# Kernel tail: last token group's output matmuls split and started early, last chunk finished and stored in halves, constant loads moved to the scalar queue

A Trainium2 kernel in raw Bass for eight cores, reviewed for correctness before it was run.

## The reference

~~~python
import numpy as np
import jax
import jax.numpy as jnp
def _softmax(x, axis=-1):
    return jax.nn.softmax(x, axis=axis)
def _gelu(x):
    return jax.nn.gelu(x, approximate=True)
def _silu(x):
    return jax.nn.silu(x)
def _sigmoid(x):
    return jax.nn.sigmoid(x)
def _layernorm(x, axis=-1, eps=1e-5):
    m = jnp.mean(x, axis=axis, keepdims=True)
    v = jnp.var(x, axis=axis, keepdims=True)
    return (x - m) / jnp.sqrt(v + eps)
def _scatter_add(tgt, idx, src, axis=0):
    return tgt.at[idx].add(src)
def _segment_sum(src, seg, n):
    return jax.ops.segment_sum(src, seg, n)
kernel_name = 'mk_seq_preln_d1_jaxref_4096_4e7b45'
def setup_inputs(seed: int = 0):
    np.random.seed(seed)
    _w = jnp.asarray
    def _L0_attn_setup():
        import jax, jax.numpy as jnp
        import numpy as np
        N_STATE = 64
        SEQ_L = 4096
        BATCH, HCH = (16, 512)
        DT_MIN, DT_MAX = (0.001, 0.1)
        def _make_DPLR_HiPPO(N):
            P = np.sqrt(1 + 2 * np.arange(N))
            A = P[:, None] * P[None, :]
            A = np.tril(A) - np.diag(np.arange(N))
            nhippo = -A
            p = 0.5 * np.sqrt(2 * np.arange(1, N + 1) + 1.0)
            q = 2 * p
            S = nhippo + p[:, None] * q[None, :]
            Lambda, V = np.linalg.eig(S)
            Vc = V.conj().T
            p_t = Vc @ p
            q_t = Vc @ q.conj()
            return (Lambda, p_t, q_t, Vc)
        def _ri(z):
            return np.stack([z.real, z.imag], axis=-1).astype(np.float32)
        def _cplx(x_ri):
            return x_ri[..., 0] + 1j * x_ri[..., 1]
        def _s4_kernel(Lambda, p, q, B, Ct, step, L):
            Omega = jnp.exp(-2j * jnp.pi * (jnp.arange(L) / L))
            g = 2.0 / step * ((1.0 - Omega) / (1.0 + Omega))
            c = 2.0 / (1.0 + Omega)
            denom = g[:, None] - Lambda[None, :]
            cauchy = lambda v: (v[None, :] / denom).sum(-1)
            k00 = cauchy(Ct.conj() * B)
            k01 = cauchy(Ct.conj() * p)
            k10 = cauchy(q.conj() * B)
            k11 = cauchy(q.conj() * p)
            at_roots = c * (k00 - k01 * (1.0 / (1.0 + k11)) * k10)
            return jnp.fft.ifft(at_roots, L).real
        key = jax.random.key(seed)
        k_u, k_ct, k_b, k_d, k_ls = jax.random.split(key, 5)
        Lambda, p, q, Vc = _make_DPLR_HiPPO(N_STATE)
        u = jax.random.normal(k_u, (BATCH, HCH, SEQ_L), dtype=jnp.float32)
        Ct_ri = jax.random.normal(k_ct, (1, N_STATE, 2), dtype=jnp.float32) / np.sqrt(N_STATE)
        Bp = jax.random.normal(k_b, (N_STATE, 1), dtype=jnp.float32) / np.sqrt(N_STATE)
        D = jax.random.uniform(k_d, (1,), dtype=jnp.float32)
        log_step = jax.random.uniform(k_ls, (1,), dtype=jnp.float32, minval=np.log(DT_MIN), maxval=np.log(DT_MAX))
        return {'u': u, 'Lambda_ri': jnp.asarray(_ri(Lambda)), 'p_ri': jnp.asarray(_ri(p)), 'q_ri': jnp.asarray(_ri(q)), 'Vc_ri': jnp.asarray(_ri(Vc)), 'Ct_ri': Ct_ri, 'Bp': Bp, 'D': D, 'log_step': log_step}
    _L0_attn_in = _L0_attn_setup()
    def _L0_ffn_setup():
        import jax, jax.numpy as jnp
        import numpy as np
        BATCH, SEQ, D = (2, 2048, 4096)
        K, TOPK, RANK = (64, 16, 16)
        ALPHA = 32.0
        SCALING = ALPHA / RANK
        key = jax.random.key(seed)
        k1, k2, k3, k4 = jax.random.split(key, 4)
        x = jax.random.normal(k1, (BATCH, SEQ, D), dtype=jnp.float32)
        A = jax.random.normal(k2, (K, RANK, D), dtype=jnp.float32) * 0.02
        B = jax.random.normal(k3, (K, D, RANK), dtype=jnp.float32) * 0.02
        Wr = jax.random.normal(k4, (K, D), dtype=jnp.float32) * 0.02
        return {'x': x, 'A': A, 'B': B, 'Wr': Wr}
    _L0_ffn_in = _L0_ffn_setup()
    _d = {
        "L0_attn_u": _L0_attn_in["u"],
        "L0_attn_Lambda_ri": _L0_attn_in["Lambda_ri"],
        "L0_attn_p_ri": _L0_attn_in["p_ri"],
        "L0_attn_q_ri": _L0_attn_in["q_ri"],
        "L0_attn_Vc_ri": _L0_attn_in["Vc_ri"],
        "L0_attn_Ct_ri": _L0_attn_in["Ct_ri"],
        "L0_attn_Bp": _L0_attn_in["Bp"],
        "L0_attn_D": _L0_attn_in["D"],
        "L0_attn_log_step": _L0_attn_in["log_step"],
        "L0_ffn_A": _L0_ffn_in["A"],
        "L0_ffn_B": _L0_ffn_in["B"],
        "L0_ffn_Wr": _L0_ffn_in["Wr"],
    }
    _x0 = _d["L0_attn_u"]
    _d["L0_attn_u"] = jax.random.normal(jax.random.fold_in(jax.random.key(seed), 1), (2, 8192, 4096), dtype=_x0.dtype)
    del _x0
    return _d
def reference(L0_attn_u, L0_attn_Lambda_ri, L0_attn_p_ri, L0_attn_q_ri, L0_attn_Vc_ri, L0_attn_Ct_ri, L0_attn_Bp, L0_attn_D, L0_attn_log_step, L0_ffn_A, L0_ffn_B, L0_ffn_Wr):
    def _L0_attn_ref(u, Lambda_ri, p_ri, q_ri, Vc_ri, Ct_ri, Bp, D, log_step):
        import jax, jax.numpy as jnp
        import numpy as np
        N_STATE = 64
        SEQ_L = 4096
        BATCH, HCH = (16, 512)
        DT_MIN, DT_MAX = (0.001, 0.1)
        def _make_DPLR_HiPPO(N):
            P = np.sqrt(1 + 2 * np.arange(N))
            A = P[:, None] * P[None, :]
            A = np.tril(A) - np.diag(np.arange(N))
            nhippo = -A
            p = 0.5 * np.sqrt(2 * np.arange(1, N + 1) + 1.0)
            q = 2 * p
            S = nhippo + p[:, None] * q[None, :]
            Lambda, V = np.linalg.eig(S)
            Vc = V.conj().T
            p_t = Vc @ p
            q_t = Vc @ q.conj()
            return (Lambda, p_t, q_t, Vc)
        def _ri(z):
            return np.stack([z.real, z.imag], axis=-1).astype(np.float32)
        def _cplx(x_ri):
            return x_ri[..., 0] + 1j * x_ri[..., 1]
        def _s4_kernel(Lambda, p, q, B, Ct, step, L):
            Omega = jnp.exp(-2j * jnp.pi * (jnp.arange(L) / L))
            g = 2.0 / step * ((1.0 - Omega) / (1.0 + Omega))
            c = 2.0 / (1.0 + Omega)
            denom = g[:, None] - Lambda[None, :]
            cauchy = lambda v: (v[None, :] / denom).sum(-1)
            k00 = cauchy(Ct.conj() * B)
            k01 = cauchy(Ct.conj() * p)
            k10 = cauchy(q.conj() * B)
            k11 = cauchy(q.conj() * p)
            at_roots = c * (k00 - k01 * (1.0 / (1.0 + k11)) * k10)
            return jnp.fft.ifft(at_roots, L).real
        L = u.shape[-1]
        Lambda = _cplx(Lambda_ri)
        p = _cplx(p_ri)
        q = _cplx(q_ri)
        Vc = _cplx(Vc_ri)
        Ct = _cplx(Ct_ri).reshape(-1)
        B = (Vc @ Bp.astype(Vc.dtype)).reshape(-1)
        step = jnp.exp(log_step)[0]
        K = _s4_kernel(Lambda, p, q, B, Ct, step, L).astype(u.dtype)
        n = 2 * L
        y = jnp.fft.irfft(jnp.fft.rfft(u, n=n) * jnp.fft.rfft(K, n=n), n=n)[..., :L]
        return y + D[0] * u
    def _L0_ffn_ref(x, A, B, Wr):
        import jax, jax.numpy as jnp
        import numpy as np
        BATCH, SEQ, D = (2, 2048, 4096)
        K, TOPK, RANK = (64, 16, 16)
        ALPHA = 32.0
        SCALING = ALPHA / RANK
        prefix = x.shape[:-1]
        xf = x.reshape(-1, x.shape[-1])
        N = xf.shape[0]
        scores = xf @ Wr.T
        top_vals, top_idx = jax.lax.top_k(scores, TOPK)
        gates = jax.nn.softmax(top_vals, axis=-1)
        G = jnp.zeros((N, K), xf.dtype).at[jnp.arange(N)[:, None], top_idx].set(gates)
        h = jnp.einsum('nd,krd->nkr', xf, A)
        out = jnp.einsum('nkr,kdr->nd', h * G[:, :, None], B)
        return (out * SCALING).reshape(*prefix, -1)
    x = L0_attn_u
    x = x + _L0_attn_ref(_layernorm(x, axis=-1), L0_attn_Lambda_ri, L0_attn_p_ri, L0_attn_q_ri, L0_attn_Vc_ri, L0_attn_Ct_ri, L0_attn_Bp, L0_attn_D, L0_attn_log_step)
    x = x + _L0_ffn_ref(_layernorm(x, axis=-1), L0_ffn_A, L0_ffn_B, L0_ffn_Wr)
    return x
~~~

## The kernel before

This version passed the check below.

Parts that the change does not touch are left out, as marked.

~~~python
import numpy as np
import ml_dtypes
import concourse.bass as bass
import concourse.mybir as mybir
from concourse.bass_utils import run_bass_kernel_spmd
F32 = mybir.dt.float32
BF16 = mybir.dt.bfloat16
AF = mybir.ActivationFunctionType
ALU = mybir.AluOpType
AX = mybir.AxisListType.X
NTOK = 2048
DM = 4096
NG = 8
GT = 256
NC = 16
NCK = NG * NC
NDB = 32
XW = 322
R = 21
NST = 3
NST2 = 5
NLD = 8
NSTO = 16
NP2 = [0] + [11] * (NG - 1)
FILL = 4
LAG = [9] + [2] * (NG - 1)
EPS = 1e-5
BF = ml_dtypes.bfloat16
SCRATCH = 2048
def build_nc():
    nc = bass.Bass("TRN2", target_bir_lowering=False, dynamic_dma_scratch_size=SCRATCH)
    u_in = nc.dram_tensor("u_in", [NCK, 128, 512], F32, kind="ExternalInput")
    u_tok = nc.dram_tensor("u_tok", [NTOK, DM], F32, kind="ExternalInput")
    at_in = nc.dram_tensor("at_in", [16, 128, 2048], F32, kind="ExternalInput")
    bt_in = nc.dram_tensor("bt_in", [16, 128, 2048], F32, kind="ExternalInput")
    wrt_in = nc.dram_tensor("wrt_in", [128, NDB * 66], F32, kind="ExternalInput")
    pcol_in = nc.dram_tensor("pcol_in", [128, 21], F32, kind="ExternalInput")
    vcb_in = nc.dram_tensor("vcb_in", [64, 129], F32, kind="ExternalInput")
    cst_in = nc.dram_tensor("cst_in", [128, 341], F32, kind="ExternalInput")
    identf_in = nc.dram_tensor("identf_in", [128, 128], F32, kind="ExternalInput")
    identb_in = nc.dram_tensor("identb_in", [128, 128], BF16, kind="ExternalInput")
    y_out = nc.dram_tensor("y_out", [NCK, 128, 512], F32, kind="ExternalOutput")
# ... lines 43 to 51 left out
    BT_OFF = off[0]
    Bt_sb = alloc("Bt_sb", [128, NDB * 1024], BF16)
    X1B = alloc("X1B", [128, NDB * XW], BF16)
    xnr = alloc("xnr", [128, 4 * 512], BF16)
# ... lines 56 to 59 left out
    HT = alloc("HT", [128, 8 * GT], BF16)
    MbRb = alloc("MbRb", [128, 512], F32)
    state = alloc("state", [128, 2 * GT], BF16)
    cm_T = alloc("cm_T", [128, 256], BF16)
    cm_ET = alloc("cm_ET", [128, 256], BF16)
    cm_O1T = alloc("cm_O1T", [128, 256], BF16)
    cm_MtT = alloc("cm_MtT", [128, 128], BF16)
    identf = alloc("identf", [128, 128], F32)
    identb = alloc("identb", [128, 128], BF16)
    onesf = alloc("onesf", [128, 128], F32)
    onesb = alloc("onesb", [128, 128], BF16)
# ... lines 71 to 92 left out
    XX = ph0("XX", [128, 128], F32)
# ... lines 94 to 99 left out
    Dg1 = ph0("Dg1", [128, 128], F32)
    cst = ph0("cst", [128, 341], F32)
    pcol = ph0("pcol", [128, 21], F32)
    pc = ph0("pc", [128, 21], F32)
    vcb = ph0("vcb", [64, 129], F32)
    wk = ph0("wk", [128, 48], F32)
    LT = ph0("LT", [2, 128], F32)
    RT = ph0("RT", [2, 128], F32)
    lvl = ph0("lvl", [128, 192], F32)
    VL = ph0("VL", [128, 768], F32)
# ... lines 110 to 115 left out
    B = [nc.alloc_psum_tensor(f"B{k}", [128, 512], F32) for k in range(8)]
    sem = nc.alloc_semaphore
    ld0, wrd = sem("ld0"), sem("wrd")
    atd = [sem(f"at{k}") for k in range(8)]
    btd = [sem(f"bt{k}") for k in range(8)]
    ldx = [sem(f"ldx{k}") for k in range(NLD)]
    sty = [sem(f"sty{k}") for k in range(NSTO)]
    tkd = [sem(f"tk{k}") for k in range(NST)]
    tk2 = [sem(f"tk2_{k}") for k in range(NST2)]
    sv, sa, st_ = sem("setup_v"), sem("setup_a"), sem("setup_t")
    g_vl = sem("g_vl")
    tk0 = [sem(f"tk0_{k}") for k in range(4)]
    tk1 = [sem(f"tk1_{k}") for k in range(4)]
    x_tr, x_ev = sem("x_transposed"), sem("x_evicted")
    n_gp, n_tr, n_ev = sem("xn_normalised"), sem("xn_transposed"), sem("xn_evicted")
    v_bn, l1 = sem("v_bn"), sem("ln1_chain")
    g_xn, t_st, s_st, t_cv, v_x1, s_x1 = sem("g_xn"), sem("t_st"), sem("s_st"), sem("t_cv"), sem("v_x1"), sem("s_x1")
    t_h, t_sc, gv, ga = sem("t_h"), sem("t_sc"), sem("gate_v"), sem("gate_a")
    v_hs, v_hp, t_tr, s_ht = sem("v_hs"), sem("v_hp"), sem("t_tr"), sem("s_ht")
    t_o, v_y = sem("t_o"), sem("v_y")
    s_wr, t_a1, v_a1 = sem("s_wr"), sem("t_a1"), sem("v_a1")
    IDF = identf.ap()
    JJ, LMASK, SGN = cst.ap()[:, 0:128], cst.ap()[:, 128:320], cst.ap()[:, 320:341]
    S = [t.ap() for t in Sch]
    T = [t.ap() for t in Tch]
    def wc(i, w=1):
        return wk.ap()[:, i:i + w]
    def pcc(i, w=1):
        return pc.ap()[:, i:i + w]
    ISTEP, STEP, BV = wc(0), wc(1), wc(2)
    TS = ["bv", "rt", "sum", "lt", "S0", "T0", "bh"]
    for k in range(1, 18):
        TS += [f"S{k}"] if k <= 15 else []
        TS += [f"T{k}"] if k <= 16 else []
        TS += [f"V{k - 1}", f"U{k - 1}"] if k <= 8 else []
        TS += ["U8"] if k == 9 else []
        TS += ["et"] if k == 10 else []
        TS += [f"X{k - 13}"] if k >= 13 else []
    TS += ["u", "levels", "t1", "l64", "l32"]
    TN = {n: i + 1 for i, n in enumerate(TS)}
    AS = ["istep", "step", "ch", "bv", "rt"]
# ... lines 157 to 163 left out
    AN = {n: i + 1 for i, n in enumerate(AS)}
    VN = {}
    def slot(n):
        return ring.ap()[:, (n % R) * 512:(n % R + 1) * 512]
    def xn(n, b):
        if n < NC:
            return XN0.ap()[:, n * 512 + b * GT:n * 512 + (b + 1) * GT]
        return xnr.ap()[:, (n % 4) * 512 + b * GT:(n % 4) * 512 + (b + 1) * GT]
    def x1b_tile(d, t):
        return X1B.ap()[:, d * XW + 194 * t:d * XW + 194 * t + 128]
# ... lines 174 to 195 left out
    def x_unit(j):
        t, p = j // 8, j % 8
        src = TOK0.ap()[:, 4096 * (p // 4) + 2048 * t + 512 * (p % 4):][:, 0:512]
        return src, bass.AP(ring, 1024 * p + 128 * t, [[R * 512, 128], [512, 2], [GT, 2], [1, 128]])
    def xn_unit(j):
        t, p = j % 2, j // 2
        src = TOK0.ap()[:, 4096 * (p // 4) + 2048 * t + 512 * (p % 4):][:, 0:512]
        return (src, x1b_chunk(j),
                B[3].ap().bitcast(BF16)[:, 0:512],
                bass.AP(XN0, 1024 * p + 128 * t, [[NC * 512, 128], [512, 2], [GT, 2], [1, 128]]))
    def tok_place(q):
        k = q % 16 % NST2 if q < 48 else q % NST
        if k == 3:
            return hs.ap()[:, :]
        if k == 4:
            return hp.ap().bitcast(F32)[:, :]
        return tokst.ap()[:, 512 * k:512 * (k + 1)]
    def bt_home(q):
        return (q + 4) % 8
    def cv_bank(n):
        return 2 + n % NC if n >= NC and n % NC in (2, 3) else n % 2
    def out_bank(n):
        return 4 + (n + 2) % 4
    def conv_after(g, i):
        return [i - LAG[g]] if i - LAG[g] >= FILL else []
    def conv_left(g):
        return range(NC - LAG[g - 1], NC)
    MV3 = mv.ap().rearrange("p (t k) -> p t k", k=4)
    MEAN = [mv.ap()[:, 4 * t:4 * t + 1] for t in range(2)]
    LNV2, RSTD2 = MV3[:, :, 2:3], MV3[:, :, 3:4]
    RSTD = [mv.ap()[:, 4 * t + 3:4 * t + 4] for t in range(2)]
    def halves(ap):
        return ap.rearrange("p (b j) -> p b j", b=2)
    MEANB = MbRb.ap()[:, 0:GT].unsqueeze(1).broadcast_to([128, 2, GT])
    RSTDB = MbRb.ap()[:, GT:2 * GT].unsqueeze(1).broadcast_to([128, 2, GT])
    def gc(k, w=2):
        return gcol.ap()[:, 2 * k:2 * k + w]
    NMR = gcol.ap()[:, 20:22]
    SSQ, NM2, MSQ, NVAR, LNG, R2, NB, Z, RZ = [gc(k) for k in range(9)]
    EPSC = gcol.ap()[:, 30:31]
    def g1(c2, t):
        return c2[:, t:t + 1]
    def vector_stat(v, q):
# ... lines 239 to 248 left out
        else:
            v.wait_ge(tkd[q % NST], 16 * ((q - 48) // NST + 1))
            src = tok_place(q)
        if q >= 16 and q % 16 == 0:
            v.wait_ge(l1, l1n(q // 16 - 1, 2))
        v.bn_stats(bns.ap()[:, 48 * t + 6 * p:48 * t + 6 * (p + 1)], src).then_inc(v_bn, 1)
# ... lines 255 to 267 left out
    def vector_diag(v, g):
# ... lines 269 to 272 left out
        for t in range(2):
            v.tensor_scalar(hs.ap()[:, 128 * t:128 * (t + 1)], IDF, MEAN[t], None, ALU.mult).then_inc(l1, 1)
        for t in range(2):
            v.tensor_scalar(hs.ap()[:, 256 + 128 * t:256 + 128 * (t + 1)], IDF, RSTD[t], None,
                            ALU.mult).then_inc(l1, 1)
    def vector_setup(v):
# ... lines 279 to 309 left out
        TL, LL = wc(38, 2), wc(40, 2)
# ... lines 311 to 314 left out
        done(v.memset(cm_T.ap(), 0.0), "zero")
        v.wait_ge(ld0, 80)
        tt(pc.ap(), pcol.ap(), SGN, ALU.mult)
        tt(LI2, pcc(1), pcc(1), ALU.mult)
# ... lines 319 to 328 left out
        ts(T4, pcc(6, 4), D0i, ALU.mult)
        stt(DP4, pcc(2, 4), D0r, T4, ALU.mult, ALU.add)
        ts(C4, ISTEP, 4.0, ALU.mult)
        ts(NC4, ISTEP, -4.0, ALU.mult)
        ts(S1, D0r, C4, ALU.mult, None, -1.0, ALU.add)
        ts(S2, D0i, C4, ALU.mult)
        v.wait_ge(st_, TN["sum"])
        ts(AA, bank(3, 0, 1), 1.0, ALU.add)
        cp(SGI, bank(3, 1, 2))
        tt(SI2, SGI, SGI, ALU.mult)
        stt(N2, AA, AA, SI2, ALU.mult, ALU.add)
        rec(RR, N2)
        tt(R4, RR, NC4, ALU.mult)
        tt(SGR, AA, R4, ALU.mult)
        stt(SGI, SGI, -1.0, R4, ALU.mult, ALU.mult)
        ts(TL, DP4[:, 2:4], SGI, ALU.mult)
        stt(LL, DP4[:, 0:2], SGR, TL, ALU.mult, ALU.add, "L")
        ts(Dg0.ap(), IDF, S1, ALU.mult)
        ts(Dg1.ap(), JJ, S2, ALU.mult)
        vector_stat(v, 0)
        v.wait_ge(st_, TN["lt"])
        cp(LT.ap(), B[4].ap()[0:2, 0:128], "lt")
        tt(Dgs.ap(), Dg0.ap(), Dg1.ap(), ALU.add)
        tt(Dgt.ap(), Dg0.ap(), Dg1.ap(), ALU.subtract)
        vector_stat(v, 1)
        v.wait_ge(st_, TN["S0"])
        tt(S[0], bank(0, 0, 128), Dgs.ap(), ALU.add, "S0")
        v.wait_ge(st_, TN["T0"])
        tt(T[0], bank(1, 0, 128), Dgt.ap(), ALU.add, "T0")
        v.wait_ge(sa, AN["bv"])
        ts(HSTEP, STEP, 0.5, ALU.mult)
        cp(XX.ap(), IDF, "XX")
        v.wait_ge(st_, TN["bh"])
        stt(Vp.ap()[:, 255:256], bank(5, 1, 2), BV, HSTEP, ALU.add, ALU.mult, "bh")
        for k in range(1, 18):
            if k <= 15:
# ... lines 365 to 373 left out
            if k >= 13:
                v.wait_ge(st_, TN[f"X{k - 13}"])
                tt(XX.ap(), XX.ap(), bank(4, 0, 128), ALU.add, f"X{k - 13}")
            if k >= 12:
                vector_xn_unit(v, k - 12)
# ... lines 379 to 381 left out
        done(v.reduce_sum(cblk.ap(), lvl.ap().rearrange("p (m c) -> p c m", c=32), axis=AX))
        stt(cblk.ap(), LMASK[:, 0:32], pcc(20), cblk.ap(), ALU.mult, ALU.add)
        own()
        for b in range(4):
            i = v.tensor_copy(cm_T.ap()[32 * b:32 * (b + 1), 32 * b:32 * (b + 1)], cblk.ap()[32 * b:32 * (b + 1), :])
        done(i, "consts")
        vector_xn_unit(v, 6)
    def vector_colsums(v):
        v.wait_ge(t_a1, 1)
        v.tensor_copy(A1b.ap()[:, 0:512], bank(6)).then_inc(v_a1, 1)
        v.tensor_copy(A1b.ap()[:, 512:1024], bank(7)).then_inc(v_a1, 1)
    def vector_wsum(v):
        v.wait_ge(t_a1, 2)
        v.tensor_copy(W1b.ap()[:, :], bank(6, 0, 64)).then_inc(v_a1, 1)
    def vector_x1(v, n):
        v.wait_ge(t_cv, n + 1)
        if n < NC:
            wait_x(v, n)
        v.tensor_tensor(slot(n), slot(n), bank(cv_bank(n)), ALU.add).then_inc(v_x1, 1)
    def vector_y(v, n):
        v.wait_ge(t_o, n + 1)
        v.scalar_tensor_tensor(slot(n), bank(out_bank(n)), 2.0, slot(n), ALU.mult, ALU.add).then_inc(v_y, 1)
    def vector_gate(v, g):
        def after(k):
            v.wait_ge(gv, gvn(g, k))
        b3 = B[3].ap()
        gram = [b3[:, 0:128], b3[:, 260:388]]
        raw = [b3[:, 128:192], b3[:, 194:258]]
        sums = b3[:, 192:260].rearrange("p (t k) -> p t k", k=34)
        tt_, ww, ee, GG = [[x.ap()[:, 64 * t:64 * (t + 1)] for t in range(2)] for x in (gt_t, gt_w, gt_e, G_sb)]
        ma = [m8a.ap()[:, 8 * t:8 * (t + 1)] for t in range(2)]
        mb = [m8b.ap()[:, 8 * t:8 * (t + 1)] for t in range(2)]
        mx2 = m8a.ap().rearrange("p (t k) -> p t k", k=8)[:, :, 0:1].rearrange("p t k -> p (t k)")
        v.wait_ge(t_sc, 2 * (g + 1))
        if g:
            after(0)
            v.wait_ge(v_hp, 4 * g)
        for t in range(2):
            v.scalar_tensor_tensor(junk.ap()[:, 128 * t:128 * (t + 1)], gram[t], 1.0 / DM, IDF, ALU.mult, ALU.mult,
                                   accum_out=g1(SSQ, t)).then_inc(gv, 1)
        v.tensor_scalar(g1(NM2, 0), b3[:, 192:193], -1.0 / DM, None, ALU.mult).then_inc(gv, 1)
        v.tensor_scalar(g1(NM2, 1), b3[:, 258:259], -1.0 / DM, None, ALU.mult).then_inc(gv, 1)
        after(4)
        for t in range(2):
            v.scalar_tensor_tensor(tt_[t], W1b.ap()[:, :], g1(NM2, t), raw[t], ALU.mult, ALU.add).then_inc(gv, 1)
        v.tensor_tensor(MSQ, NM2, NM2, ALU.mult).then_inc(gv, 1)
        after(7)
# ... lines 429 to 451 left out
    def vector_hp(v, g, k):
# ... lines 453 to 455 left out
        if k == 0:
            if g == 0:
                v.wait_ge(v_a1, 3)
            if g + 1 < NG:
                v.wait_ge(l1, l1n(g + 1, 9))
        if i:
            v.wait_ge(v_hp, i)
        v.scalar_tensor_tensor(hs.ap()[:, :], A1b.ap()[:, 512 * half:512 * (half + 1)], g1(NM2, t),
                               bank(4 + k), ALU.mult, ALU.add).then_inc(v_hs, 1)
        v.wait_ge(v_hs, i + 1)
        if i >= 2:
# ... lines 467 to 470 left out
    def prog_vector(v):
# ... lines 472 to 481 left out
        for g in range(NG):
            if g:
                for c in conv_left(g):
                    vector_x1(v, NC * g + c)
                    if g == 1 and c >= 9:
                        vector_stat(v, 32 + c - 9)
            if g + 1 < NG:
                for q in range(7 if g == 1 else NP2[g - 1] if g else 8, 16):
                    vector_stat(v, 16 * (g + 1) + q)
                vector_ln1(v, g + 1)
                vector_diag(v, g + 1)
            if g == 0:
                vector_wsum(v)
            vector_gate(v, g)
            for k in range(4):
                vector_hp(v, g, k)
            if g + 1 < NG:
                for c in range(FILL):
                    vector_x1(v, NC * (g + 1) + c)
            for i in range(NC):
                vector_y(v, NC * g + i)
                if g + 1 < NG:
                    for c in conv_after(g, i):
                        vector_x1(v, NC * (g + 1) + c)
                if g + 2 < NG and i >= NC - NP2[g]:
                    vector_stat(v, 16 * (g + 2) + i - (NC - NP2[g]))
    def tensor_bcast(t, g):
        t.wait_ge(l1, l1n(g, 8))
        t.wait_ge(s_st, stn(g, 0))
        t.matmul(bank(2), onesf.ap()[:, :], hs.ap()[:, :], start=True, stop=True).then_inc(l1, 1)
    def tensor_x_unit(t, j):
        src = x_unit(j)[0]
        t.wait_ge(tk0[2 * (j // 8) + (j % 8) // 4], 16)
        if j >= 2:
            t.wait_ge(x_ev, j - 1)
        for b in range(4):
            m = t.transpose(bank(6 + j % 2, 128 * b, 128 * (b + 1)), src[:, 128 * b:128 * (b + 1)], IDF)
        m.then_inc(x_tr, 1)
    def tensor_xn_unit(t, j):
# ... lines 521 to 524 left out
        for b in range(4):
            m = t.transpose(out[:, 128 * b:128 * (b + 1)], x1b_tile(2 * j + b // 2, b % 2), identb.ap()[:, :])
        m.then_inc(n_tr, 1)
    def tensor_setup(t):
# ... lines 529 to 533 left out
        def mm(out, l, r):
            return t.matmul(out, l, r, start=True, stop=True)
        def warm(k):
            for _ in range(k):
                t.matmul(bank(7), onesb.ap(), HT.ap()[:, 0:512], start=True, stop=True)
        t.wait_ge(sv, VN["warm"])
        warm(8)
        t.wait_ge(ld0, 80)
        done(mm(bank(5, 0, 1), vcb.ap()[:, 0:128], vcb.ap()[:, 128:129]), "bv")
        warm(5)
        t.wait_ge(sv, VN["w"])
        done(t.transpose(B[2].ap()[0:2, 0:128], wc(24, 2), IDF), "rt")
        t.wait_ge(sv, VN["sv"])
        done(mm(bank(3, 0, 2), onesf.ap()[0:64, :], wk.ap()[0:64, 28:30]), "sum")
# ... lines 548 to 550 left out
        t.wait_ge(sv, VN["L"])
        done(t.transpose(B[4].ap()[0:2, 0:128], wc(40, 2), IDF), "lt")
        tensor_x_unit(t, 6)
        t.wait_ge(sa, AN["rt"])
# ... lines 555 to 631 left out
    def tensor_conv(t, n):
# ... lines 633 to 644 left out
        if c == 0:
            t.matmul(st, cm_ET.ap()[:, 0:128], xn(n, 0), start=True, stop=False)
            t.matmul(st, cm_ET.ap()[:, 128:256], xn(n, 1), start=False, stop=True).then_inc(t_st, 1)
        t.matmul(out[:, 0:GT], cm_T.ap()[:, 0:128], xn(n, 0), start=True, stop=(c == 0), skip_group_check=True)
        t.matmul(out[:, GT:2 * GT], cm_T.ap()[:, 128:256], xn(n, 0), start=False, stop=False, skip_group_check=True)
        m = t.matmul(out[:, GT:2 * GT], cm_T.ap()[:, 0:128], xn(n, 1), start=False, stop=(c == 0),
                     skip_group_check=True)
        if c:
            t.wait_ge(s_st, stn(g, c))
        if 0 < c < NC - 1:
            t.matmul(st, cm_ET.ap()[:, 0:128], xn(n, 0), start=True, stop=False)
            t.matmul(st, cm_ET.ap()[:, 128:256], xn(n, 1), start=False, stop=False)
            t.matmul(st, cm_MtT.ap()[:, :], cur, start=False, stop=True).then_inc(t_st, 1)
        if c:
            t.matmul(out[:, 0:GT], cm_O1T.ap()[:, 0:128], cur, start=False, stop=True, skip_group_check=True)
            m = t.matmul(out[:, GT:2 * GT], cm_O1T.ap()[:, 128:256], cur, start=False, stop=True,
                         skip_group_check=True)
        m.then_inc(t_cv, 1)
    def tensor_h(t, g, k, lo, hi):
        ti, half = k // 2, k % 2
        if lo == 0 and g:
            t.wait_ge(v_y, NC * (g - 1) + 12 + (k + 2) % 4 + 1)
        if lo == 0 and g == 0 and k >= 2:
            t.wait_ge(v_a1, 3)
        for d in range(lo, hi):
            if k == 0 and d % 2 == 0:
                t.wait_ge(s_x1, NC * g + d // 2 + 1)
            if k == 0 and g == 0 and d % 4 == 0:
                t.wait_ge(atd[d // 4], 16)
            m = t.matmul(bank(4 + k), x1b_tile(d, ti), At_sb.ap()[:, d * 1024 + 512 * half:d * 1024 + 512 * (half + 1)],
# ... lines 675 to 677 left out
    def tensor_scores(t, g, ti):
        if ti == 0:
            if g:
                t.wait_ge(s_ht, 4 * g)
            else:
                t.wait_ge(n_ev, 16)
        for d in range(NDB):
            m = t.matmul(bank(3, 194 * ti, 194 * (ti + 1)), x1b_tile(d, ti),
                         X1B.ap()[:, d * XW + 128 * ti:d * XW + 128 * ti + 194],
                         start=(d == 0), stop=(d == NDB - 1), skip_group_check=True)
        m.then_inc(t_sc, 1)
    def tensor_tr(t, g, k):
        i = 4 * g + k
        t.wait_ge(v_hp, i + 1)
        if i:
            t.wait_ge(s_ht, i)
        pb = B[3].ap().bitcast(BF16)
        for j in range(4):
            m = t.transpose(pb[:, 128 * j:128 * (j + 1)],
                            hp.ap()[:, 512 * (i % 2) + 128 * j:512 * (i % 2) + 128 * (j + 1)], identb.ap()[:, :])
        m.then_inc(t_tr, 1)
    def tensor_out(t, n):
        g, c = n // NC, n % NC
        if c == 0:
            t.wait_ge(s_ht, 4 * (g + 1))
        if c >= 4:
            t.wait_ge(v_y, n - 3)
        elif c >= 2 and g + 1 < NG:
            t.wait_ge(v_x1, NC * (g + 1) + c + 1)
        if g == 0 and c % 2 == 0:
            t.wait_ge(btd[c // 2], 16)
        for b in range(2):
            for kr in range(8):
                w = 32 * bt_home(c // 2) + (c % 2) * 16 + b * 8 + kr
                m = t.matmul(bank(out_bank(n), GT * b, GT * (b + 1)), Bt_sb.ap()[:, 128 * w:128 * (w + 1)],
                             HT.ap()[:, GT * kr:GT * (kr + 1)], start=(kr == 0), stop=(kr == 7),
                             skip_group_check=True)
        m.then_inc(t_o, 1)
    def prog_tensor(t):
        tensor_setup(t)
        for c in range(NC):
            tensor_conv(t, c)
            if c < 9:
                tensor_xn_unit(t, 7 + c)
            if c >= 2:
                tensor_h(t, 0, 0, 2 * c - 4, 2 * c - 2)
                tensor_h(t, 0, 1, 2 * c - 4, 2 * c - 2)
            if c in (3, 5, 7, 9, 11):
                tensor_colsums(t, 2 * c + 6, 2 * c + 10)
        for g in range(NG):
            more = g + 1 < NG
            if g == 0:
                tensor_h(t, 0, 0, 28, 32)
                tensor_h(t, 0, 1, 28, 32)
                t.wait_ge(v_a1, 1)
                tensor_wsum(t)
            else:
# ... lines 735 to 747 left out
            tensor_scores(t, g, 0)
            tensor_scores(t, g, 1)
            if g == 1:
                tensor_h(t, g, 2, 0, 16)
            if more:
                tensor_bcast(t, g + 1)
            tensor_h(t, g, 2, 16 if g == 1 else 0, NDB)
            tensor_h(t, g, 3, 0, 12)
            tensor_tr(t, g, 0)
            tensor_h(t, g, 3, 12, 26)
            tensor_tr(t, g, 1)
            tensor_h(t, g, 3, 26, NDB)
            if more:
                tensor_conv(t, NC * (g + 1))
            tensor_tr(t, g, 2)
            if more:
                tensor_conv(t, NC * (g + 1) + 1)
                tensor_conv(t, NC * (g + 1) + 2)
            tensor_tr(t, g, 3)
            if more:
                tensor_conv(t, NC * (g + 1) + 3)
            for i in range(NC):
                tensor_out(t, NC * g + i)
                if more:
                    for c in conv_after(g, i):
                        tensor_conv(t, NC * (g + 1) + c)
    def scalar_ln1(a, g):
        a.wait_ge(l1, l1n(g, 2))
        a.activation(LNV2, MV3[:, :, 1:2], AF.Ln, bias=EPSC, scale=1.0).then_inc(l1, 1)
        a.wait_ge(l1, l1n(g, 3))
        a.activation(RSTD2, LNV2, AF.Exp, scale=-0.5).then_inc(l1, 1)
    def scalar_mbrb(a, g):
        a.wait_ge(l1, l1n(g, 9))
        if g >= 2:
            a.wait_ge(g_xn, NC * (g - 1))
        a.copy(MbRb.ap()[:, :], bank(2)).then_inc(l1, 1)
    def scalar_state(a, n):
        g, c = n // NC, n % NC
        if c < NC - 1:
            a.wait_ge(t_st, stn(g, c + 1))
            if c >= 1:
                a.wait_ge(t_cv, n)
            a.copy(state.ap()[:, ((c + 1) % 2) * GT:((c + 1) % 2 + 1) * GT], bank(2, 0, GT)).then_inc(s_st, 1)
    def scalar_x1b(a, n):
        a.wait_ge(v_x1, n + 1)
        a.copy(x1b_chunk(n % NC), slot(n).rearrange("p (b t j) -> p b t j", b=2, t=2)).then_inc(s_x1, 1)
    def scalar_store(a, n):
        a.wait_ge(v_y, n + 1)
        if n >= NSTO:
            a.wait_ge(sty[n % NSTO], 16 * (n // NSTO))
        a.dma_start(out=y_out.ap()[n], in_=slot(n)).then_inc(sty[n % NSTO], 16)
    def scalar_gate(a, g):
        a.wait_ge(gv, gvn(g, 8))
        a.activation(LNG, NVAR, AF.Ln, bias=EPSC, scale=-1.0).then_inc(ga, 1)
        a.wait_ge(ga, gan(g, 1))
        a.activation(R2, LNG, AF.Exp, scale=-0.5).then_inc(ga, 1)
        a.wait_ge(gv, gvn(g, 15))
        for t in range(2):
            a.activation(gt_e.ap()[:, 64 * t:64 * (t + 1)], gt_t.ap()[:, 64 * t:64 * (t + 1)], AF.Exp,
                         bias=g1(NB, t), scale=g1(R2, t)).then_inc(ga, 1)
    def scalar_ht(a, g, k):
        ti, half, i = k // 2, k % 2, 4 * g + k
        a.wait_ge(t_tr, i + 1)
        if g:
            a.wait_ge(t_o, NC * g)
        ht3 = HT.ap().rearrange("p (k t j) -> p k t j", t=2, j=128)
        pb = B[3].ap().bitcast(BF16)[:, 0:512].rearrange("p (k j) -> p k j", j=128)
        a.copy(ht3[:, 4 * half:4 * (half + 1), ti, :], pb).then_inc(s_ht, 1)
    def scalar_x_unit(a, j):
        a.wait_ge(x_tr, j + 1)
        a.copy(x_unit(j)[1], bank(6 + j % 2).rearrange("p (c b j) -> p c b j", c=2, b=2)).then_inc(x_ev, 1)
    def scalar_setup(a):
        n = [0]
        def done(ins, name):
            n[0] += 1
            assert AN[name] == n[0], name
            ins.then_inc(sa, 1)
        a.wait_ge(sv, VN["memsets"])
        a.activation(gcol.ap()[:, 29:30], EPSC, AF.Exp)
        a.wait_ge(ld0, 80)
        done(a.activation(ISTEP, pcol.ap()[:, 19:20], AF.Exp, scale=-1.0), "istep")
        done(a.activation(STEP, pcol.ap()[:, 19:20], AF.Exp), "step")
        done(a.copy(U0.ap()[:, 0:1], pcol.ap()[:, 18:19]), "ch")
        a.wait_ge(st_, TN["bv"])
        done(a.copy(BV, bank(5, 0, 1)), "bv")
        a.wait_ge(st_, TN["rt"])
        done(a.copy(RT.ap(), B[2].ap()[0:2, 0:128]), "rt")
        for j in range(8):
            scalar_x_unit(a, j)
        for k in range(1, 17):
            a.wait_ge(st_, TN[f"T{k}"])
            done(a.copy(T[k], bank(1, 0, 128)), f"T{k}")
            if k <= 8:
                w = 1 << (k - 1)
                a.wait_ge(st_, TN[f"V{k - 1}"])
                done(a.copy(Vp.ap()[:, 256 - 2 * w:256 - w], bank(2, 0, w)), f"V{k - 1}")
# ... lines 844 to 869 left out
    def prog_scalar(a):
# ... lines 871 to 876 left out
        for g in range(NG):
            n1 = NC * (g + 1)
            more = g + 1 < NG
            if g:
                for c in conv_left(g):
                    scalar_state(a, NC * g + c)
                    scalar_x1b(a, NC * g + c)
            if more:
                scalar_ln1(a, g + 1)
                scalar_mbrb(a, g + 1)
            scalar_gate(a, g)
            scalar_ht(a, g, 0)
            scalar_ht(a, g, 1)
            if more:
                scalar_state(a, n1)
            scalar_ht(a, g, 2)
            if more:
                scalar_state(a, n1 + 1)
                scalar_state(a, n1 + 2)
            scalar_ht(a, g, 3)
            if more:
                scalar_state(a, n1 + 3)
                for c in range(FILL):
                    scalar_x1b(a, n1 + c)
            for i in range(NC):
                cs = conv_after(g, i) if more else []
                for c in cs:
                    scalar_state(a, n1 + c)
                scalar_store(a, NC * g + i)
                for c in cs:
                    scalar_x1b(a, n1 + c)
    def gpsimd_xn(p, n):
        g, c = n // NC, n % NC
        wait_x(p, n)
        if c == 0:
            p.wait_ge(l1, l1n(g, 10))
        if n >= NC + 4:
            p.wait_ge(t_cv, n - 3)
        i = n - NC
        if i:
            p.wait_ge(g_xn, i)
        out = xnr.ap()[:, (n % 4) * 512:(n % 4 + 1) * 512]
        p.tensor_tensor(halves(xm.ap()), halves(slot(n)), MEANB, ALU.subtract).then_inc(g_xm, 1)
        p.wait_ge(g_xm, i + 1)
        p.tensor_tensor(halves(out), halves(xm.ap()), RSTDB, ALU.mult).then_inc(g_xn, 1)
    g_xm = sem("g_xm")
    def gpsimd_weights(p, dst, src, sems, q, home):
        p.dma_start(out=dst.ap()[:, 4096 * home:4096 * (home + 1)].rearrange("p (d j) -> p d j", d=2),
                    in_=bass.AP(src, 2 * q * 262144, [[2048, 128], [262144, 2], [1, 2048]])).then_inc(sems[q], 16)
    def gpsimd_xn_unit(p, j):
        src, out, _, _ = xn_unit(j)
        p.tensor_scalar(out, src.rearrange("p (b t j) -> p b t j", b=2, t=2), RSTD[j % 2], NMR[:, j % 2:j % 2 + 1], ALU.mult, ALU.add).then_inc(n_gp, 1)
    def prog_gpsimd(p):
        p.wait_ge(tk0[2], 16)
# ... lines 931 to 960 left out
        for q in range(2):
            gpsimd_weights(p, Bt_sb, bt_in, btd, q, bt_home(q))
        p.wait_ge(t_cv, NC)
        for q in range(2, 4):
            gpsimd_weights(p, Bt_sb, bt_in, btd, q, bt_home(q))
        p.wait_ge(v_bn, 32)
        for q in range(4, 6):
            gpsimd_weights(p, Bt_sb, bt_in, btd, q, bt_home(q))
        gpsimd_xn(p, NC)
        gpsimd_xn(p, NC + 1)
        p.wait_ge(btd[0], 16)
        gpsimd_weights(p, Bt_sb, bt_in, btd, 6, bt_home(6))
        gpsimd_xn(p, NC + 2)
        p.wait_ge(btd[1], 16)
        gpsimd_weights(p, Bt_sb, bt_in, btd, 7, bt_home(7))
        for n in range(NC + 3, NCK):
            gpsimd_xn(p, n)
    def sync_tok(y, q):
        g, t, k = q // 16, (q % 16) // 8, q % 8
        if q < 48:
            if q == 35:
                y.wait_ge(v_hp, 4)
            if q == 36:
                y.wait_ge(t_tr, 4)
            if q >= 32 + NST2:
                y.wait_ge(v_bn, q - NST2 + 1)
        else:
            y.wait_ge(v_bn, max(48, q - NST + 1))
        y.dma_start(out=tok_place(q),
                    in_=u_tok.ap()[GT * g + 128 * t:GT * g + 128 * (t + 1), 512 * k:512 * (k + 1)]
                    ).then_inc(tk2[q % 16 % NST2] if q < 48 else tkd[q % NST], 16)
    def sync_load(y, n):
        if n >= NC + NLD:
            y.wait_ge(ldx[n % NLD], 16 * ((n - NC) // NLD))
        y.dma_start(out=slot(n), in_=u_in.ap()[n]).then_inc(ldx[n % NLD], 16)
    def sync_refill(y, n):
        y.wait_ge(sty[n % NSTO], 16 * (n // NSTO + 1))
        if n + R < NCK:
            sync_load(y, n + R)
    def prog_sync(y):
        y.dma_start(out=pcol.ap(), in_=pcol_in.ap()).then_inc(ld0, 16)
        y.dma_start(out=cst.ap(), in_=cst_in.ap()).then_inc(ld0, 16)
        y.dma_start(out=IDF, in_=identf_in.ap()).then_inc(ld0, 16)
        y.dma_start(out=vcb.ap(), in_=vcb_in.ap()).then_inc(ld0, 16)
        y.dma_start(out=identb.ap(), in_=identb_in.ap()).then_inc(ld0, 16)
        for t in range(2):
            for h in range(2):
                y.dma_start(out=TOK0.ap()[:, 4096 * h + 2048 * t:4096 * h + 2048 * (t + 1)],
                            in_=u_tok.ap()[128 * t:128 * (t + 1), 2048 * h:2048 * (h + 1)]).then_inc(tk0[2 * t + h], 16)
        y.dma_start(out=wrst.ap(), in_=wrt_in.ap()).then_inc(wrd, 16)
        y.wait_ge(sv, VN["consts"])
        y.wait_ge(sa, AN["l32"])
        y.wait_ge(atd[6], 16)
        for t in range(2):
            for h in range(2):
                y.dma_start(out=TK1.ap()[:, DM * t + 2048 * h:DM * t + 2048 * (h + 1)],
                            in_=u_tok.ap()[GT + 128 * t:GT + 128 * (t + 1), 2048 * h:2048 * (h + 1)]
                            ).then_inc(tk1[2 * t + h], 16)
        for n in range(NC, R):
            sync_load(y, n)
        for g in range(NG):
            for i in range(NC):
                if 0 < g < NG - 2 and i >= 13 - NP2[g]:
                    sync_tok(y, 16 * (g + 2) + i - 13 + NP2[g])
                if g == 0 and i == NC + NC - R:
                    for q in range(NST2):
                        sync_tok(y, 32 + q)
                sync_refill(y, NC * g + i)
            if g + 2 < NG:
                for q in range(3 + NP2[g] if g else NST2, 16):
                    sync_tok(y, 16 * (g + 2) + q)
# ... lines 1032 to 1038 left out
_NC_CACHE = None
def _get_nc():
    global _NC_CACHE
    if _NC_CACHE is None:
        _NC_CACHE = build_nc()
    return _NC_CACHE
def unlayout(y):
    return y.reshape(NG, NC, 128, 2, GT).transpose(0, 4, 1, 3, 2).reshape(NTOK, DM)
def kernel(L0_attn_u, L0_attn_Lambda_ri, L0_attn_p_ri, L0_attn_q_ri,
           L0_attn_Vc_ri, L0_attn_Ct_ri, L0_attn_Bp, L0_attn_D,
# ... lines 1049 to 1060 left out
    lo = [lam[:, 0], lam[:, 1]] + [p[:, i] for i in (1, 0, 0, 1, 0, 1, 1, 0)] + [q[:, i] for i in (1, 0, 0, 1)] \
        + [p[:, i] for i in (0, 1, 1, 0)] + [ct[:, 1]]
    pcol = np.empty((128, 21), np.float32)
    pcol[0:64, 0:19] = np.stack(up, 1)
    pcol[64:128, 0:19] = np.stack(lo, 1)
    pcol[:, 19] = np.asarray(L0_attn_log_step, np.float32)[0]
    pcol[:, 20] = np.asarray(L0_attn_D, np.float32)[0]
    vcb = np.empty((64, 129), np.float32)
    vcb[:, 0:64] = np.asarray(L0_attn_Vc_ri, np.float32)[:, :, 0].T
    vcb[:, 64:128] = np.asarray(L0_attn_Vc_ri, np.float32)[:, :, 1].T
    vcb[:, 128] = np.asarray(L0_attn_Bp, np.float32).reshape(64)
    eye = np.eye(128, dtype=np.float32)
    cst = np.ones((128, 341), np.float32)
    cst[:, 0:128] = np.roll(eye, 64, axis=1) * np.where(np.arange(128) < 64, -1.0, 1.0)[:, None]
    j, c = np.arange(128)[:, None] % 32, np.arange(32)[None, :]
    cst[:, 128:160] = j == c
    for i, m in enumerate((1, 2, 4, 8, 16)):
        cst[:, 160 + 32 * i:192 + 32 * i] = (j // (2 * m) == c // (2 * m)) & (j % (2 * m) < m) & (c % (2 * m) >= m)
# ... lines 1079 to 1102 left out
~~~

## The change

The change shortens both ends of the kernel. In the last token group the first three output chunks run their `kr` 0..3 matmuls while the fourth `HT` quarter is still being prepared, and the output banks are renumbered so that these chunks land in banks already drained. The last chunk is computed in two column halves in separate PSUM banks, so its first half can be added and stored while the second is still on TensorE. The five constant loads move from the sync queue to the scalar queue, so the token loads are issued sooner.

~~~diff
--- before.py
+++ after.py
@@ -13,8 +13,9 @@
 NG = 8
 GT = 256
 NC = 16
 NCK = NG * NC
+LAST = NCK - NC
 NDB = 32
 XW = 322
 R = 21
 NST = 3
@@ -132,8 +133,9 @@
     g_xn, t_st, s_st, t_cv, v_x1, s_x1 = sem("g_xn"), sem("t_st"), sem("s_st"), sem("t_cv"), sem("v_x1"), sem("s_x1")
     t_h, t_sc, gv, ga = sem("t_h"), sem("t_sc"), sem("gate_v"), sem("gate_a")
     v_hs, v_hp, t_tr, s_ht = sem("v_hs"), sem("v_hp"), sem("t_tr"), sem("s_ht")
     t_o, v_y = sem("t_o"), sem("v_y")
+    t_oh, v_yh = sem("t_o_half"), sem("v_y_half")
     s_wr, t_a1, v_a1 = sem("s_wr"), sem("t_a1"), sem("v_a1")
     IDF = identf.ap()
     JJ, LMASK, SGN = cst.ap()[:, 0:128], cst.ap()[:, 128:320], cst.ap()[:, 320:341]
     S = [t.ap() for t in Sch]
@@ -214,9 +216,9 @@
         return (q + 4) % 8
     def cv_bank(n):
         return 2 + n % NC if n >= NC and n % NC in (2, 3) else n % 2
     def out_bank(n):
-        return 4 + (n + 2) % 4
+        return 4 + (n + 2 if n < LAST else n) % 4
     def conv_after(g, i):
         return [i - LAG[g]] if i - LAG[g] >= FILL else []
     def conv_left(g):
         return range(NC - LAG[g - 1], NC)
@@ -397,8 +399,17 @@
         v.wait_ge(t_cv, n + 1)
         if n < NC:
             wait_x(v, n)
         v.tensor_tensor(slot(n), slot(n), bank(cv_bank(n)), ALU.add).then_inc(v_x1, 1)
+    def vector_y_last(v):
+        n = NCK - 1
+        for b in range(2):
+            if b:
+                v.wait_ge(t_o, n + 1)
+            else:
+                v.wait_ge(t_oh, 1)
+            s = slot(n)[:, GT * b:GT * (b + 1)]
+            v.scalar_tensor_tensor(s, bank(out_bank(n) if b else 0, 0, GT), 2.0, s, ALU.mult, ALU.add).then_inc(v_yh, 1)
     def vector_y(v, n):
         v.wait_ge(t_o, n + 1)
         v.scalar_tensor_tensor(slot(n), bank(out_bank(n)), 2.0, slot(n), ALU.mult, ALU.add).then_inc(v_y, 1)
     def vector_gate(v, g):
@@ -498,8 +509,11 @@
             if g + 1 < NG:
                 for c in range(FILL):
                     vector_x1(v, NC * (g + 1) + c)
             for i in range(NC):
+                if NC * g + i == NCK - 1:
+                    vector_y_last(v)
+                    break
                 vector_y(v, NC * g + i)
                 if g + 1 < NG:
                     for c in conv_after(g, i):
                         vector_x1(v, NC * (g + 1) + c)
@@ -712,8 +726,33 @@
                 m = t.matmul(bank(out_bank(n), GT * b, GT * (b + 1)), Bt_sb.ap()[:, 128 * w:128 * (w + 1)],
                              HT.ap()[:, GT * kr:GT * (kr + 1)], start=(kr == 0), stop=(kr == 7),
                              skip_group_check=True)
         m.then_inc(t_o, 1)
+    def tensor_out_part(t, n, part):
+        c = n % NC
+        if part == 0:
+            t.wait_ge(s_ht, 4 * (NG - 1) + 3)
+        else:
+            t.wait_ge(s_ht, 4 * NG)
+        for b in range(2):
+            for kr in range(4 * part, 4 * part + 4):
+                w = 32 * bt_home(c // 2) + (c % 2) * 16 + b * 8 + kr
+                m = t.matmul(bank(out_bank(n), GT * b, GT * (b + 1)), Bt_sb.ap()[:, 128 * w:128 * (w + 1)],
+                             HT.ap()[:, GT * kr:GT * (kr + 1)], start=(b == 0 and kr == 0), stop=(kr == 7),
+                             skip_group_check=True)
+        if part:
+            m.then_inc(t_o, 1)
+    def tensor_out_last(t):
+        n, c = NCK - 1, NC - 1
+        t.wait_ge(v_y, n - 3)
+        for b in range(2):
+            for kr in range(8):
+                w = 32 * bt_home(c // 2) + (c % 2) * 16 + b * 8 + kr
+                m = t.matmul(bank(out_bank(n) if b else 0, 0, GT), Bt_sb.ap()[:, 128 * w:128 * (w + 1)],
+                             HT.ap()[:, GT * kr:GT * (kr + 1)], start=(kr == 0), stop=(kr == 7))
+            if b == 0:
+                m.then_inc(t_oh, 1)
+        m.then_inc(t_o, 1)
     def prog_tensor(t):
         tensor_setup(t)
         for c in range(NC):
             tensor_conv(t, c)
@@ -762,16 +801,24 @@
             tensor_tr(t, g, 2)
             if more:
                 tensor_conv(t, NC * (g + 1) + 1)
                 tensor_conv(t, NC * (g + 1) + 2)
+            if not more:
+                tensor_out_part(t, LAST, 0)
+                tensor_out_part(t, LAST + 1, 0)
             tensor_tr(t, g, 3)
+            if not more:
+                tensor_out_part(t, LAST + 2, 0)
+                for i in range(3):
+                    tensor_out_part(t, LAST + i, 1)
             if more:
                 tensor_conv(t, NC * (g + 1) + 3)
-            for i in range(NC):
+            for i in range(0 if more else 3, NC if more else NC - 1):
                 tensor_out(t, NC * g + i)
                 if more:
                     for c in conv_after(g, i):
                         tensor_conv(t, NC * (g + 1) + c)
+        tensor_out_last(t)
     def scalar_ln1(a, g):
         a.wait_ge(l1, l1n(g, 2))
         a.activation(LNV2, MV3[:, :, 1:2], AF.Ln, bias=EPSC, scale=1.0).then_inc(l1, 1)
         a.wait_ge(l1, l1n(g, 3))
@@ -790,8 +837,15 @@
             a.copy(state.ap()[:, ((c + 1) % 2) * GT:((c + 1) % 2 + 1) * GT], bank(2, 0, GT)).then_inc(s_st, 1)
     def scalar_x1b(a, n):
         a.wait_ge(v_x1, n + 1)
         a.copy(x1b_chunk(n % NC), slot(n).rearrange("p (b t j) -> p b t j", b=2, t=2)).then_inc(s_x1, 1)
+    def scalar_store_last(a):
+        n = NCK - 1
+        a.wait_ge(sty[n % NSTO], 16 * (n // NSTO))
+        for b in range(2):
+            a.wait_ge(v_yh, b + 1)
+            a.dma_start(out=y_out.ap()[n][:, GT * b:GT * (b + 1)], in_=slot(n)[:, GT * b:GT * (b + 1)]
+                        ).then_inc(sty[n % NSTO], 16)
     def scalar_store(a, n):
         a.wait_ge(v_y, n + 1)
         if n >= NSTO:
             a.wait_ge(sty[n % NSTO], 16 * (n // NSTO))
@@ -821,8 +875,13 @@
         def done(ins, name):
             n[0] += 1
             assert AN[name] == n[0], name
             ins.then_inc(sa, 1)
+        a.dma_start(out=pcol.ap(), in_=pcol_in.ap()).then_inc(ld0, 16)
+        a.dma_start(out=cst.ap(), in_=cst_in.ap()).then_inc(ld0, 16)
+        a.dma_start(out=IDF, in_=identf_in.ap()).then_inc(ld0, 16)
+        a.dma_start(out=vcb.ap(), in_=vcb_in.ap()).then_inc(ld0, 16)
+        a.dma_start(out=identb.ap(), in_=identb_in.ap()).then_inc(ld0, 16)
         a.wait_ge(sv, VN["memsets"])
         a.activation(gcol.ap()[:, 29:30], EPSC, AF.Exp)
         a.wait_ge(ld0, 80)
         done(a.activation(ISTEP, pcol.ap()[:, 19:20], AF.Exp, scale=-1.0), "istep")
@@ -901,9 +960,12 @@
             for i in range(NC):
                 cs = conv_after(g, i) if more else []
                 for c in cs:
                     scalar_state(a, n1 + c)
-                scalar_store(a, NC * g + i)
+                if NC * g + i < NCK - 1:
+                    scalar_store(a, NC * g + i)
+                else:
+                    scalar_store_last(a)
                 for c in cs:
                     scalar_x1b(a, n1 + c)
     def gpsimd_xn(p, n):
         g, c = n // NC, n % NC
@@ -993,17 +1055,12 @@
         if n >= NC + NLD:
             y.wait_ge(ldx[n % NLD], 16 * ((n - NC) // NLD))
         y.dma_start(out=slot(n), in_=u_in.ap()[n]).then_inc(ldx[n % NLD], 16)
     def sync_refill(y, n):
-        y.wait_ge(sty[n % NSTO], 16 * (n // NSTO + 1))
+        y.wait_ge(sty[n % NSTO], 16 * (n // NSTO + (2 if n == NCK - 1 else 1)))
         if n + R < NCK:
             sync_load(y, n + R)
     def prog_sync(y):
-        y.dma_start(out=pcol.ap(), in_=pcol_in.ap()).then_inc(ld0, 16)
-        y.dma_start(out=cst.ap(), in_=cst_in.ap()).then_inc(ld0, 16)
-        y.dma_start(out=IDF, in_=identf_in.ap()).then_inc(ld0, 16)
-        y.dma_start(out=vcb.ap(), in_=vcb_in.ap()).then_inc(ld0, 16)
-        y.dma_start(out=identb.ap(), in_=identb_in.ap()).then_inc(ld0, 16)
         for t in range(2):
             for h in range(2):
                 y.dma_start(out=TOK0.ap()[:, 4096 * h + 2048 * t:4096 * h + 2048 * (t + 1)],
                             in_=u_tok.ap()[128 * t:128 * (t + 1), 2048 * h:2048 * (h + 1)]).then_inc(tk0[2 * t + h], 16)
~~~

## The check

The check is the build for the chip, then a run in the instruction-level simulator with its race detector on. The run must end, and the outputs must be finite and agree with the reference within bounds. The ways it can end:

A. it passes
B. a data race: two accesses to the same memory (SBUF, PSUM or DRAM) that nothing orders, a PSUM bank conflict among them
C. a semaphore race: a wait that different increments can meet, or an increment or clear that is not ordered with a wait and can change what the wait sees
D. deadlock or hang: instructions wait on each other for ever, whether the build finds the cycle, the simulator stops, or the run times out
E. NaN or inf turns up in an output or on the way
F. wrong values: finite, but they differ from the reference by more than the check allows
G. a read of memory that was never written or still holds another tile's data, or an access out of bounds
H. the build refuses the kernel: no space, an operand or instruction that the hardware rules do not allow, or a check of the builder such as low-precision accumulation
I. the chip stops the program with an error

## The review, before the run

**Early output parts, `HT` side.** `scalar_ht` writes `ht3[:, 4 * half:4 * (half + 1), ti, :]`. So `kr` 0..3 needs k=0 and k=2, and `kr` 4..7 needs k=1 and k=3. Part 0 waits for `4 * (NG - 1) + 3` = 31, which covers k=0,1,2. Part 1 waits for 32. The k=3 copy writes only columns from 1024 up, while part 0 reads 0..1023, so the two are disjoint.

**Early output parts, bank side.** `out_bank` gives banks 4, 5, 6 for 112, 113, 114. These held `tensor_h` results k=0,1,2, which `vector_hp` drains. `s_ht` ≥ 31 implies `t_tr` ≥ 31, then `v_hp` ≥ 31, and each `v_hp` step follows its `v_hs` wait, so all three banks are read out. Chunk 115 takes bank 7, which hp k=3 reads. By then part 1 has waited for `s_ht` 32.

**Written bits.** This place deserves the least trust. The Trainium skill's PSUM page says that a starting matmul clears the bits of the whole bank, so a start on each half would make part 1 of `b=0` overwrite part 0. The code uses `start=(b == 0 and kr == 0)`. The `b=1`, `kr=0` matmul then finds clear bits and overwrites. Every later matmul of both halves accumulates. Only bank 3 (transpose) and the other output banks are touched between the parts. `tensor_conv` already uses this idiom.

**Deadlock.** Part 0 of chunks 112 and 113 sits before `tensor_tr(t, g, 3)`. It needs only transposes 0..2, already issued, and `scalar_ht` 0..2, whose `t_o` ≥ 112 comes from earlier groups. `vector_hp` k=3 needs `tensor_h` k=3, also already issued. There is no cycle.

**Bank renumbering.** `tensor_h` of group 7 waits on `v_y` for chunks 108..111, which keep the old mapping. Inside group 7, chunk n waits for `v_y` ≥ n-3, meaning chunk n-4 is done; that chunk has the same bank under n%4. `tensor_out` now starts at i=3 and skips its c==0 wait, which part 1 covers.

**Last chunk.** n=127 waits for `v_y` ≥ 124, so chunk 123 has left bank 7. Bank 0 was last used by convolution 126, read by `vector_x1`. TensorE has since waited on `s_x1` up to 128, which follows `v_x1`. Each half has its own bank, and VectorE reads bank 0 while TensorE writes bank 7. Both use columns 0:256 on both engines.

**Counts.** `t_o` gets 112 + 3 + 12 + 1 = 128. `v_y` ends at 127, and `scalar_store` waits for at most 127. `t_oh` reaches 1 and `v_yh` reaches 2, as their waits expect. `sty[15]` stands at 112 before the last stores, which `scalar_store_last` waits for. Two stores bring it to 144, and `sync_refill(127)` waits for 16·(7+2) = 144. No wait asks for the ambiguous 128.

**Half stores.** The two DMAs write disjoint columns of `y_out[127]` and read disjoint halves of `slot(127)`, each after its own `v_yh` value. Their DRAM rows interleave with nothing ordering the two writes. A detector that compared only address bounds would object; an element-exact one will not.

**Constant loads.** The same five transfers add 16 each to `ld0`. TensorE, VectorE and ScalarE still wait for 80 before use. Sync's later loads, which may reuse setup memory, follow `sv` "consts", which follows VectorE's `ld0` wait. Nothing shown relied on sync issue order.

**Shapes and numerics.** All output, `HT` and half-store slices are [128, 256] and the summation order over `kr` is unchanged. There is no new SBUF allocation, and only two semaphores are added.

Chances: A 87%, B 5%, C 2%, D 1%, E 1%, F 2%, G 0.5%, H 1%, I 0.5%.

Forecast: A

## The result

The version passed the check. It also gave the right result on a Trainium2 chip.

## Which parts matter

Each of these was run through the same check:

- the change without its part at lines 905 to 1005 (from `scalar_store(a, NC * g + i)`) of the kernel before: failed with a data race ("RaceCondition: Single-core race (core 0) / WRITE(pcol_117) without proper synchronization with prior op WRITE(pcol_117) that updates ld0 to 16, but this WRITE only waited on ld0 >= 0. Both are SDMA packets (numbered per (queue, engine) ring, over the whole run, in the order their producers registered them): prior is packets on HWDGE queue of SP (qSPDynamicHW) engines 0,1,2,3,4,5,6,7,8,9,10,11,12,13,14,15 (#0 on engine 0); current is packets on HWDGE queue of Activation (qActDynamicHW) engines 0,1,2,3,4,5,6,7,8,9,10,11,12,13,14,15 (#0 on engine 0): differ")

## Why

The two output parts share a PSUM bank per chunk, and the written bits keep their sums right. The Trainium skill's page "PSUM — Partial Sum Buffer" says that a starting matmul clears the bits of the whole bank, in the quadrants it writes, while the data stays. Part 0 runs `kr` 0..3 of both halves before part 1 adds `kr` 4..7. The code gives `start=(b == 0 and kr == 0)`, so the bits are cleared once, before anything in the bank needs keeping. The `b=1`, `kr=0` matmul finds clear bits and overwrites. With `start=(kr == 0)`, as in `tensor_out`, the second half would clear the first half's bits, and part 1 would overwrite those four terms. `tensor_out` may use that form because its first half is finished when the second starts. The slip was not run.

The early start also depends on the new bank map. Part 0 waits for `s_ht` ≥ 4·7 + 3 = 31, which covers `scalar_ht` of k = 0, 1 and 2, and so the `vector_hp` reads of banks 4, 5 and 6. Under `4 + (n + 2 if n < LAST else n) % 4`, chunks 112, 113 and 114 use exactly those banks. Under the old map they would use banks 6, 7 and 4. Chunk 113 could then overwrite the k=3 result in bank 7 before `vector_hp` reads it (not run). Chunk 115 takes bank 7 after part 1 has waited for `s_ht` 32. The old map stays below `LAST`, as the `v_y` wait in `tensor_h` needs: for group 7 and k=0 it asks for chunk 110, which is in bank 4.

`HT` is safe because `scalar_ht` of k=3 writes columns from 1024 up, while part 0 reads columns 0 to 1023. Part 0 adds no cycle. For chunks 112 and 113 it precedes `tensor_tr(t, g, 3)` in TensorE order, but the copies it waits for need only transposes 0 to 2, which come earlier.

The last chunk uses two banks: bank 0 for the first half, bank 7 for the second. VectorE can read the first after `t_oh` while TensorE fills the other. Bank 0 last held convolution 126, and the VectorE add that reads it comes before the group's `vector_y` calls. The wait `v_y` ≥ 124 shows chunk 123 has left bank 7.

The counts close. `t_o` reaches 112 + 3 + 12 + 1 = 128. `v_y` ends at 127, the largest value `scalar_store` asks for. `sty[15]` stands at 112 after seven stores. Two half stores raise it to 144, and `sync_refill` of chunk 127 waits for 16·(7 + 2) = 144. Left at 128, that wait could be met by a mix of increments from both stores (not run).

The constant loads had to be moved, not copied. Without the part at lines 905 to 1005, sync kept its five loads while ScalarE also issued them. The check reported a race on `WRITE(pcol_117)` between the SP and Activation queues. Ten loads could also have let `ld0` reach 80 before each constant had landed. With one set, 80 means that all five have.

That run stopped at the duplicate load, so it says nothing about the store and refill lines removed with it. No run isolates the bank map, the start flags or the `s_ht` waits; they rest on the code and the full pass. No timing was shown.

## On a chip

This version also gave the right result on a Trainium2 chip, so the pass carried over here. In general, a simulator pass leaves open how the engines line up in time on silicon: the Trainium skill's page "PSUM — Partial Sum Buffer" says the hardware does not arbitrate when two engines touch the same bank and quadrant. Nothing shown says how often the chip run was repeated.

## The review in hindsight

The review forecast A, and the result was A. The deciding step was the written-bits analysis: it saw that a start on each half "would make part 1 of `b=0` overwrite part 0", and closed the point with the line `start=(b == 0 and kr == 0)`. It also counted `sty[15]` from 112 to 144 and noted that no wait on it asks for 128.

A further point it weighed was the pair of half stores, whose "DRAM rows interleave with nothing ordering the two writes". The check accepted them, as the review expected of an element-exact detector.

The constant loads were argued correctly, since sync's copies are removed. The run with that removal left out shows how much hangs on it; the review said "The same five transfers add 16 each" without saying what duplicates would do. On the bank renumbering it showed that the new map works but did not show why it is needed: under the old map chunk 113 would fall in bank 7, which might still await its `vector_hp` read. That is an omission, not an error.

## What to carry to other kernels

When an accumulation is split so that two column groups of one PSUM bank are open together, let only the first matmul in each bank and quadrant start, and check that the later group finds clear bits. When work is moved earlier, recompute which bank it lands in and which reader that bank still has. When a DMA moves to another queue, see that the old issue is removed: a duplicate writes the same tile unordered, as the run without that part showed. When one store becomes two on a semaphore, wait for the total of both.
